# A change to a kernel

A Trainium2 kernel in Tile for eight cores. Each change is traced through the code before it is run; then its result is given, and at the end why.

## The inputs

From the reference program:

~~~python
kernel_name = 'mk_seq_postln_d1_jaxref_r4_88f30e'
~~~

The reference program's inputs, by name, type and shape, before any split over the cores:

~~~text
L0_attn_x: bfloat16 [16, 512, 256]
L0_attn_qkv_w: bfloat16 [768, 256]
L0_attn_proj_w: bfloat16 [256, 256]
L0_attn_proj_b: bfloat16 [256]
L0_attn_slopes: bfloat16 [16]
L0_ffn_routing_W: bfloat16 [8, 256]
L0_ffn_expert_bias: bfloat16 [8]
L0_ffn_sW1: bfloat16 [256, 128]
L0_ffn_sb1: bfloat16 [128]
L0_ffn_sW2: bfloat16 [128, 256]
L0_ffn_sb2: bfloat16 [256]
L0_ffn_rW1: bfloat16 [8, 256, 128]
L0_ffn_rb1: bfloat16 [8, 128]
L0_ffn_rW2: bfloat16 [8, 128, 256]
L0_ffn_rb2: bfloat16 [8, 256]
~~~

## The kernel

This version passes the check below.

~~~python
import math
import ml_dtypes
import numpy as np
from concourse import bass, mybir
from concourse.bass import MemoryType
BF = mybir.dt.bfloat16
F32 = mybir.dt.float32
ACT = mybir.ActivationFunctionType
ALU = mybir.AluOpType
AX = mybir.AxisListType
EXP_SET = "natural_log_exp_and_others"
SILU_SET = "silu_and_others"
GROUPS = [(0, 6), (6, 5), (11, 5)]
GROUP_OF = [g for g, (_, n) in enumerate(GROUPS) for _ in range(n)]
KR = 96
KA = 101
def input_shard_spec():
    return {"L0_attn_x": (("core_a", "core_b", "hbm"), None, None)}
def _constants():
    bf = ml_dtypes.bfloat16
    ident = np.eye(128, dtype=np.float32)
    perm = np.zeros((128, 128), np.float32)
    for j in range(128):
        base, d = j // 16 * 16, j % 16
        perm[base + (d + 8) % 16, j] = 1.0
    inv = (1.0 / 10000.0 ** (np.arange(0, 16, 2, dtype=np.float32) / np.float32(16))).astype(np.float32)
    ang = (np.arange(512, dtype=np.float32)[:, None] * inv[None, :]).astype(np.float32)
    sin = np.tile(np.sin(ang), (1, 2)).T
    cos = np.tile(np.cos(ang), (1, 2)).T
    sgn = np.where(np.arange(16) < 8, -1.0, 1.0)[:, None]
    cost = np.tile(cos, (8, 1))
    sint = np.tile(sin * sgn, (8, 1))
    dist = np.minimum(np.arange(128)[:, None] - np.arange(128)[None, :], 0).astype(np.float32)
    c128 = np.concatenate([ident, perm, cost, sint, dist], axis=1).astype(bf)
    k = np.arange(512)
    krow = np.stack([k % 128, k // 128 * 128, np.ones(512), np.ones(512), np.ones(512)])
    krow = np.tile(krow[:, None, :], (1, 6, 1)).reshape(5, 6 * 512).astype(bf)
    qpos = np.tile(k[None, :].astype(np.float32), (16, 1))
    return np.ascontiguousarray(c128), np.ascontiguousarray(krow), np.ascontiguousarray(qpos)
def kernel(tc, ins, outs):
    nc = tc.nc
    x_in = ins["L0_attn_x"]
    out = outs[0]
    c128_np, krow_np, qpos_np = _constants()
    c128_d = nc.inline_tensor(c128_np, name="c128")
    krow_d = nc.inline_tensor(krow_np, name="krow")
    qpos_d = nc.inline_tensor(qpos_np, name="qpos")
    groups = [list(range(8))]
    with (
        tc.tile_pool(name="const", bufs=1) as cp,
        tc.tile_pool(name="big", bufs=1) as bp,
        tc.tile_pool(name="work", bufs=2) as wp,
        tc.tile_pool(name="dram", bufs=1, space=MemoryType.DRAM) as dp,
        tc.tile_pool(name="ppool", bufs=5) as pp,
        tc.tile_pool(name="ps", bufs=2, space=MemoryType.PSUM) as ps_s,
        tc.tile_pool(name="po", bufs=1, space=MemoryType.PSUM) as ps_o,
        tc.tile_pool(name="ph", bufs=2, space=MemoryType.PSUM) as ps_h,
        tc.tile_pool(name="py", bufs=1, space=MemoryType.PSUM) as ps_y,
        nc.allow_low_precision(reason="bf16 activations"),
        tc.manual_schedule(engines={mybir.EngineType.PE, mybir.EngineType.Activation}),
    ):
        c128 = cp.tile([128, 1408], BF, name="c128t")
        nc.sync.dma_start(out=c128[:], in_=c128_d[:, :])
        ident, perm = c128[:, 0:128], c128[:, 128:256]
        cs_tab = c128[:, 256:1280].rearrange("p (t n) -> p t n", t=2)
        dist = c128[:, 1280:1408]
        xs = bp.tile([128, 8, 256], BF, name="xs")
        xv = x_in[:, :, :].flatten_outer_dims().rearrange("(t p) c -> p t c", p=128)
        nc.scalar.dma_start(out=xs[:, 0:4, :], in_=xv[:, 0:4, :])
        wn = bp.tile([128, 6, 256], BF, name="wn")
        wv = ins["L0_attn_qkv_w"][:, :].rearrange("(t p) c -> p t c", p=128)
        nc.gpsimd.dma_start(out=wn[:, 0:4, :], in_=wv[:, 0:4, :])
        slb = cp.tile([128, 16], BF, name="slb")
        nc.sync.dma_start(out=slb[:], in_=ins["L0_attn_slopes"][:].unsqueeze(0).to_broadcast([128, 16]))
        sl16 = cp.tile([16, 1], BF, name="sl16")
        nc.sync.dma_start(out=sl16[:], in_=ins["L0_attn_slopes"][:].unsqueeze(1))
        qpos = cp.tile([16, 512], F32, name="qpost")
        nc.sync.dma_start(out=qpos[:], in_=qpos_d[:, :])
        kt = bp.tile([128, 2, 3, 512], BF, name="kt")
        nc.scalar.dma_start(out=kt[KR:KA, :, :, :], in_=krow_d[:, :].rearrange("r (b g n) -> r b g n", b=2, g=3))
        nc.scalar.dma_start(out=wn[:, 4:6, :], in_=wv[:, 4:6, :])
        nc.sync.dma_start(out=xs[:, 4:8, :], in_=xv[:, 4:8, :])
        pwn = bp.tile([128, 2, 256], BF, name="pwn")
        nc.sync.dma_start(out=pwn[:], in_=ins["L0_attn_proj_w"][:, :].rearrange("(t p) c -> p t c", p=128))
        pbb = bp.tile([128, 256], BF, name="pbb")
        nc.sync.dma_start(out=pbb[:], in_=ins["L0_attn_proj_b"][:].unsqueeze(0).to_broadcast([128, 256]))
        rwn = cp.tile([8, 256], BF, name="rwn")
        nc.sync.dma_start(out=rwn[:], in_=ins["L0_ffn_routing_W"][:, :])
        ebb = cp.tile([128, 8], BF, name="ebb")
        nc.sync.dma_start(out=ebb[:], in_=ins["L0_ffn_expert_bias"][:].unsqueeze(0).to_broadcast([128, 8]))
        w1 = bp.tile([128, 9, 2, 128], BF, name="w1")
        for e in range(8):
            nc.sync.dma_start(out=w1[:, e, :, :], in_=ins["L0_ffn_rW1"][e, :, :].rearrange("(t p) h -> p t h", p=128))
        nc.sync.dma_start(out=w1[:, 8, :, :], in_=ins["L0_ffn_sW1"][:, :].rearrange("(t p) h -> p t h", p=128))
        w2 = bp.tile([128, 9, 256], BF, name="w2")
        nc.sync.dma_start(out=w2[:, 0:8, :], in_=ins["L0_ffn_rW2"][:, :, :].rearrange("e h d -> h e d"))
        nc.sync.dma_start(out=w2[:, 8, :], in_=ins["L0_ffn_sW2"][:, :])
        b1n = cp.tile([9, 128], BF, name="b1n")
        nc.sync.dma_start(out=b1n[0:8, :], in_=ins["L0_ffn_rb1"][:, :])
        nc.sync.dma_start(out=b1n[8:9, :], in_=ins["L0_ffn_sb1"][:].unsqueeze(0))
        b2 = cp.tile([9, 256], BF, name="b2")
        nc.sync.dma_start(out=b2[0:8, :], in_=ins["L0_ffn_rb2"][:, :])
        nc.sync.dma_start(out=b2[8:9, :], in_=ins["L0_ffn_sb2"][:].unsqueeze(0))
        nc.scalar.preload_act_table_set(EXP_SET)
        qm = bp.tile([128, 16, 1024], BF, name="qm")
        for b in range(2):
            for h0 in range(0, 16, 4):
                nc.gpsimd.memset(qm[0:KR, h0 : h0 + 4, b * 512 : b * 512 + 512].bitcast(mybir.dt.uint32), 0)
        sl8 = cp.tile([128, 16], F32, name="sl8")
        nc.vector.tensor_scalar(sl8[:], slb[:], 8.0, None, op0=ALU.mult)
        c16 = cp.tile([16, 1], F32, name="c16")
        nc.vector.tensor_scalar(c16[:], sl16[:], 32.0, None, op0=ALU.mult)
        cq = cp.tile([16, 512], F32, name="cq")
        arow = cp.tile([16, 5, 512], BF, name="arow")
        nc.vector.tensor_scalar(cq[:], qpos[:], 0.0, c16[:], op0=ALU.mult, op1=ALU.add)
        nc.vector.tensor_copy(arow[:, 0, :], cq[:])
        nc.vector.tensor_copy(arow[:, 1, :], cq[:])
        nc.vector.tensor_scalar(cq[:], qpos[:], c16[:], -1.0, op0=ALU.mult, op1=ALU.mult)
        for i in range(2, 5):
            nc.vector.tensor_copy(arow[:, i, :], cq[:])
            if i < 4:
                nc.vector.tensor_sub(cq[:], cq[:], arow[:, i, :])
        arow_d = dp.tile([16, 5, 512], BF, name="arow_d")
        nc.sync.dma_start(out=arow_d[:], in_=arow[:])
        for b in range(2):
            nc.sync.dma_start(
                out=qm[KR:KA, :, b * 512 : b * 512 + 512], in_=arow_d[:].rearrange("h r n -> r h n")
            )
        edec = bp.tile([128, 16, 128], BF, name="edec")
        vt = bp.tile([128, 8, 16, 17], BF, name="vt")
        nc.vector.memset(vt[:, :, :, 16:17], 1.0)
        cT = bp.tile([9, 4, 256], BF, name="cT")
        nc.vector.memset(cT[:], 1.0)
        wT = bp.tile([128, 2, 1024], BF, name="wT")
        xT = bp.tile([128, 2, 2, 512], BF, name="xT")
        vpT = bp.tile([128, 2, 2, 256], BF, name="vpT")
        def xpose8(dst, srcs, engine):
            t = ps_s.tile([128, 1024], BF, name="s")
            for i, (src, idm) in enumerate(srcs):
                nc.tensor.transpose(t[:, i * 128 : (i + 1) * 128], src, idm)
            if engine == "act":
                nc.scalar.copy(dst, t[:].rearrange("p (a n) -> p a n", a=2))
            else:
                nc.vector.tensor_copy(dst, t[:].rearrange("p (a n) -> p a n", a=2))
        def cchunk(t, cc):
            return t[:, cc * 128 : (cc + 1) * 128]
        def w_pose(half, engine):
            srcs = []
            for cc in range(2):
                for t in (half, 2 + half):
                    for idm in (ident, perm):
                        srcs.append((cchunk(wn[:, t, :], cc), idm))
            xpose8(wT[:, :, half * 512 : half * 512 + 512], srcs, engine)
        def x_pose(b, engine):
            srcs = [(cchunk(xs[:, b * 4 + t, :], cc), ident) for cc in range(2) for t in range(4)]
            xpose8(xT[:, b, :, :], srcs, engine)
        def vp_pose(engine):
            srcs = []
            for w, base in ((wn, 4), (pwn, 0)):
                for cc in range(2):
                    for t in range(2):
                        srcs.append((cchunk(w[:, base + t, :], cc), ident))
            xpose8(vpT[:].rearrange("p a c n -> p a (c n)"), srcs, engine)
        x_pose(0, "act")
        w_pose(0, "dve")
        def rope(b, half, which, pool):
            tmp = wp.tile([128, 2, 512], BF, name="ropetmp")
            if pool == "s":
                t = ps_s.tile([128, 2, 512], F32, name="s")
                parts = [t[:, 0, :], t[:, 1, :]]
            else:
                parts = None
            for r in range(2):
                if parts is None:
                    dst = ps_h.tile([128, 512], F32, name="h")[:]
                else:
                    dst = parts[r]
                col = half * 512 + which * 256 + r * 128
                for cc in range(2):
                    nc.tensor.matmul(
                        dst, lhsT=wT[:, cc, col : col + 128], rhs=xT[:, b, cc, :], start=cc == 0, stop=cc == 1
                    )
                if parts is None:
                    nc.vector.tensor_mul(tmp[:, r, :], dst, cs_tab[:, r, :])
                    yield
            if parts is not None:
                nc.vector.tensor_mul(tmp[:], t[:], cs_tab)
            dense = wp.tile([128, 512], BF, name="dense", bufs=4)
            nc.vector.tensor_add(dense[:], tmp[:, 0, :], tmp[:, 1, :])
            h_lo, h_hi = half * 8, half * 8 + 8
            for g, (g0, n) in enumerate(GROUPS):
                a, z = max(g0, h_lo), min(g0 + n, h_hi)
                if a >= z:
                    continue
                if which == 1:
                    nc.sync.dma_start(
                        out=kt[(a - g0) * 16 : (z - g0) * 16, b, g, :], in_=dense[(a - h_lo) * 16 : (z - h_lo) * 16, :]
                    )
                else:
                    for h in range(a, z):
                        eng = nc.sync if h % 2 == 0 else nc.gpsimd
                        eng.dma_start(
                            out=qm[(h - g0) * 16 : (h - g0) * 16 + 16, h, b * 512 : b * 512 + 512],
                            in_=dense[(h - h_lo) * 16 : (h - h_lo) * 16 + 16, :],
                        )
            yield
        for b in range(2):
            for g, (g0, n) in enumerate(GROUPS):
                if n < 6:
                    nc.gpsimd.memset(kt[64:KR, b, g, :].bitcast(mybir.dt.uint32), 0)
        def vproj(b, pair):
            t = ps_h.tile([128, 2, 256], F32, name="h")
            for i in range(2):
                tok = pair * 2 + i
                for cc in range(2):
                    nc.tensor.matmul(
                        t[:, i, :],
                        lhsT=xT[:, b, cc, tok * 128 : tok * 128 + 128],
                        rhs=vpT[:, 0, cc, :],
                        start=cc == 0,
                        stop=cc == 1,
                    )
            nc.vector.tensor_copy(
                vt[:, b * 4 + pair * 2 : b * 4 + pair * 2 + 2, :, 0:16],
                t[:].rearrange("p t (h d) -> p t h d", h=16),
            )
            yield
        def run(gen):
            for _ in gen:
                pass
        run(rope(0, 0, 1, "s"))
        run(rope(0, 0, 0, "s"))
        w_pose(1, "act")
        vp_pose("act")
        run(rope(0, 1, 1, "s"))
        run(rope(0, 1, 0, "s"))
        for h in range(16):
            nc.scalar.activation(edec[:, h, :], dist, ACT.Exp, scale=sl8[:, h : h + 1])
        run(vproj(0, 0))
        run(vproj(0, 1))
        x_pose(1, "dve")
        xb = bp.tile([128, 8, 256], BF, name="xb")
        for t in range(8):
            nc.gpsimd.tensor_add(xb[:, t, :], xs[:, t, :], pbb[:])
        rwT = cp.tile([128, 2, 8], BF, name="rwT")
        b1T = cp.tile([128, 9], F32, name="b1T")
        def small_pose():
            t = ps_h.tile([128, 512], BF, name="h")
            for cc in range(2):
                nc.tensor.transpose(t[:, cc * 8 : cc * 8 + 8], cchunk(rwn[:], cc), ident[0:8, 0:8])
            nc.tensor.transpose(t[:, 16:25], b1n[:], ident[0:9, 0:9])
            nc.vector.tensor_copy(rwT[:], t[:, 0:16].rearrange("p (c e) -> p c e", c=2))
            nc.vector.tensor_copy(b1T[:], t[:, 16:25])
            yield
        units = [(b, j) for b in range(2) for j in (0, 2)]
        p_tiles = {}
        pv_tiles = {}
        o_tiles = {}
        def scores(n):
            u, h = divmod(n, 16)
            b, j0 = units[u]
            g = GROUP_OF[h]
            q0 = b * 512 + j0 * 128
            s = ps_s.tile([128, 4, 256], F32, name="s")
            for kb in range(4):
                def mm(rows, c0, c1):
                    nc.tensor.matmul(
                        s[:, kb, c0:c1],
                        lhsT=kt[0:rows, b, g, kb * 128 : kb * 128 + 128],
                        rhs=qm[0:rows, h, q0 + c0 : q0 + c1],
                        start=True,
                        stop=True,
                    )
                if kb < j0:
                    mm(KA, 0, 256)
                elif kb == j0:
                    mm(KR, 0, 128)
                    mm(KA, 128, 256)
                else:
                    mm(KR, 0, 256)
            p = pp.tile([128, 1280], BF, name="p")
            nc.scalar.activation(p[:, 0:1024], s[:].rearrange("p k q -> p (k q)"), ACT.Exp, scale=0.25)
            d = p[:, j0 * 256 : j0 * 256 + 768].rearrange("p (a n) -> p a n", a=2)[:, :, 0:128]
            nc.gpsimd.tensor_mul(d, d, edec[:, h, :].unsqueeze(1).to_broadcast([128, 2, 128]))
            p_tiles[n] = p
        def pv(n):
            u, h = divmod(n, 16)
            b, j0 = units[u]
            p = p_tiles.pop(n)
            hb, hi = divmod(h, 8)
            if hi == 0:
                pv_tiles[u] = ps_o.tile([128, 2, 8, 17], F32, name="o")
            o = pv_tiles[u]
            for jq in range(2):
                for kb in range(4):
                    nc.tensor.matmul(
                        o[:, jq, hi, :],
                        lhsT=p[:, kb * 256 + jq * 128 : kb * 256 + jq * 128 + 128],
                        rhs=vt[:, b * 4 + kb, h, :],
                        start=kb == 0,
                        stop=kb == 3,
                    )
            if hi == 7:
                if hb == 0:
                    o_tiles[u] = wp.tile([128, 2, 256], BF, name="osb")
                r = wp.tile([128, 2, 8], F32, name="rsum")
                nc.vector.reciprocal(r[:], o[:, :, :, 16])
                nc.vector.tensor_mul(
                    o_tiles[u][:, :, hb * 128 : hb * 128 + 128].rearrange("p j (h d) -> p j h d", h=8),
                    o[:, :, :, 0:16],
                    r[:].unsqueeze(3).to_broadcast([128, 2, 8, 16]),
                )
        st = {}
        eps = cp.tile([128, 1], F32, name="eps")
        nc.vector.memset(eps[:], 1e-5)
        def layernorm_stats(y, tag):
            mv = wp.tile([128, 2, 2], F32, name="mv" + tag)
            for t in range(2):
                stats = wp.tile([128, 6], F32, name="bst" + tag)
                nc.vector.bn_stats(stats[:], y[:, t, :])
                nc.vector.bn_aggr(mv[:, t, :], stats[:])
            return mv
        def layernorm_rstd(mv, tag):
            rstd = wp.tile([128, 2], F32, name="rstd" + tag)
            nc.scalar.activation(rstd[:], mv[:, :, 1], ACT.Ln, bias=eps[:])
            nc.scalar.activation(rstd[:], rstd[:], ACT.Exp, scale=-0.5)
            return rstd
        def layernorm_apply(dst, y, mv, rstd):
            for t in range(2):
                nc.vector.tensor_scalar(
                    dst[:, t, :], y[:, t, :], mv[:, t, 0:1], rstd[:, t : t + 1], op0=ALU.subtract, op1=ALU.mult
                )
        def post(u, tail=False):
            b, j0 = units[u]
            t0 = b * 4 + j0
            osb = o_tiles[u]
            ot = ps_h.tile([128, 2, 256], BF, name="h")
            for cc in range(2):
                for t in range(2):
                    nc.tensor.transpose(ot[:, cc, t * 128 : t * 128 + 128], cchunk(osb[:, t, :], cc), ident)
            osT = wp.tile([128, 2, 256], BF, name="osT")
            nc.vector.tensor_copy(osT[:], ot[:])
            yield
            y = ps_y.tile([128, 2, 256], F32, name="y")
            nc.tensor.matmul(y[:], lhsT=ident, rhs=xb[:, t0 : t0 + 2, :], start=True, stop=False)
            for t in range(2):
                for cc in range(2):
                    nc.tensor.matmul(
                        y[:, t, :],
                        lhsT=osT[:, cc, t * 128 : t * 128 + 128],
                        rhs=vpT[:, 1, cc, :],
                        start=False,
                        stop=t == 1 and cc == 1,
                    )
            mv = layernorm_stats(y, "a")
            yield
            rstd = layernorm_rstd(mv, "a")
            x1 = wp.tile([128, 2, 256], BF, name="x1")
            layernorm_apply(x1, y, mv, rstd)
            yield
            xt = ps_h.tile([128, 2, 256], BF, name="h")
            for cc in range(2):
                for t in range(2):
                    nc.tensor.transpose(xt[:, cc, t * 128 : t * 128 + 128], cchunk(x1[:, t, :], cc), ident)
            x1T = wp.tile([128, 2, 256], BF, name="x1T")
            nc.vector.tensor_copy(x1T[:], xt[:])
            yield
            lg_ps = ps_h.tile([128, 2, 8], F32, name="h")
            for t in range(2):
                for cc in range(2):
                    nc.tensor.matmul(
                        lg_ps[:, t, :],
                        lhsT=x1T[:, cc, t * 128 : t * 128 + 128],
                        rhs=rwT[:, cc, :],
                        start=cc == 0,
                        stop=cc == 1,
                    )
            lg = wp.tile([128, 2, 8], F32, name="lg")
            nc.vector.tensor_add(lg[:], lg_ps[:], ebb[:].unsqueeze(1).to_broadcast([128, 2, 8]))
            ab = wp.tile([128, 2, 8], F32, name="ab")
            nc.vector.scalar_tensor_tensor(ab[:], lg[:], -1.0, lg[:], op0=ALU.mult, op1=ALU.min)
            yield
            sp = wp.tile([128, 2, 8], F32, name="sp")
            nc.scalar.activation(sp[:], ab[:], ACT.Exp)
            nc.scalar.activation(sp[:], sp[:], ACT.Ln, bias=1.0)
            nc.vector.scalar_tensor_tensor(sp[:], lg[:], 0.0, sp[:], op0=ALU.max, op1=ALU.add)
            yield
            av = wp.tile([128, 2, 8], F32, name="av")
            nc.scalar.activation(av[:], sp[:], ACT.Ln)
            nc.scalar.activation(av[:], av[:], ACT.Exp, scale=0.5)
            cw = wp.tile([128, 2, 8], BF, name="cw")
            for t in range(2):
                mx = wp.tile([128, 8], F32, name="mx")
                nc.vector.max(mx[:], lg[:, t, :])
                nc.vector.scalar_tensor_tensor(
                    cw[:, t, :], lg[:, t, :], mx[:, 1:2], av[:, t, :], op0=ALU.is_ge, op1=ALU.mult
                )
            yield
            yield
            ct_ps = ps_h.tile([8, 256], BF, name="h")
            for t in range(2):
                nc.tensor.transpose(ct_ps[:, t * 128 : t * 128 + 128], cw[:, t, :], ident)
            nc.vector.tensor_copy(cT[0:8, u, :], ct_ps[:])
            yield
            y = ps_y.tile([128, 2, 256], F32, name="y")
            nc.tensor.matmul(y[:], lhsT=ident, rhs=x1[:], start=True, stop=False)
            for t in range(2):
                nc.tensor.matmul(
                    y[:, t, :], lhsT=cT[:, u, t * 128 : t * 128 + 128], rhs=b2[:], start=False, stop=False
                )
            nc.scalar.preload_act_table_set(SILU_SET)
            gs = {}
            def hidden(e):
                hp = ps_h.tile([128, 2, 256], F32, name="h")
                for cc in range(2):
                    nc.tensor.matmul(
                        hp[:, 0, :], lhsT=w1[:, e, cc, :], rhs=x1T[:, cc, :], start=cc == 0, stop=cc == 1
                    )
                if e < 8:
                    for t in range(2):
                        nc.tensor.matmul(
                            hp[:, 1, t * 128 : t * 128 + 128],
                            lhsT=cw[:, t, e : e + 1].to_broadcast([128, 128]),
                            rhs=ident,
                            start=True,
                            stop=True,
                        )
                hs = wp.tile([128, 256], BF, name="hs", bufs=4)
                nc.scalar.activation(hs[:], hp[:, 0, :], ACT.Silu, bias=b1T[:, e : e + 1])
                if e < 8:
                    g = wp.tile([128, 256], BF, name="g", bufs=4)
                    nc.vector.tensor_mul(g[:], hs[:], hp[:, 1, :])
                else:
                    g = hs
                gs[e] = g
            def second(e):
                g = gs.pop(e)
                for t in range(2):
                    nc.tensor.matmul(
                        y[:, t, :], lhsT=g[:, t * 128 : t * 128 + 128], rhs=w2[:, e, :], start=False, stop=e == 7 and t == 1
                    )
            order = [8, 0, 1, 2, 3, 4, 5, 6, 7]
            for i, e in enumerate(order):
                hidden(e)
                if i >= 2:
                    second(order[i - 2])
            second(order[7])
            second(order[8])
            nc.scalar.preload_act_table_set(EXP_SET)
            yield
            mv = layernorm_stats(y, "b")
            yield
            rstd = layernorm_rstd(mv, "b")
            res = wp.tile([128, 2, 256], BF, name="res")
            layernorm_apply(res, y, mv, rstd)
            every = bp.tile([128, 8, 512], BF, name=f"every{u}")
            with tc.collective(replica_groups=groups, shared_outs=[every[:]], sems=1) as cc:
                (recv,) = cc.sems
                inc = cc.remote_dma_broadcast_einops(
                    every[:],
                    res[:].rearrange("p t c -> p (t c)"),
                    remote_sem=recv,
                    repeat="R p f -> S p R f",
                )
                cc.wait_inc(recv, inc, acquire=[every[:]])
            for t in range(2):
                ov = out[:, :, :].rearrange("(r b) (j p) c -> b j p r c", b=2, p=128)[b, j0 + t]
                nc.sync.dma_start(out=ov, in_=every[:, :, t * 256 : t * 256 + 256])
            yield
        def chain(*gens):
            for g in gens:
                yield from g
        def fill_b1():
            yield from small_pose()
            for half in range(2):
                yield from rope(1, half, 1, "h")
                yield from rope(1, half, 0, "h")
            yield from vproj(1, 0)
            yield from vproj(1, 1)
        fillers = []
        LAG = 2
        N = 64
        for n in range(N):
            if n == 1:
                fillers.append(fill_b1())
            if n >= 16 and n % 16 == LAG:
                fillers.append(post(n // 16 - 1))
            scores(n)
            for f in list(fillers):
                if next(f, "end") == "end":
                    fillers.remove(f)
            if n >= LAG:
                pv(n - LAG)
        for n in range(N - LAG, N):
            pv(n)
        for f in fillers:
            run(f)
        run(post(3))
~~~

## The check

Each version is built for the chip and then run in the instruction-level simulator with its race detector on. The run must end, and the outputs must be finite and agree with the reference within bounds. A version can fail by a data race, a semaphore race, a deadlock, NaN or inf, wrong values, a read of memory that it has not written, or a refusal by the build. The simulator fills memory that was never written with NaN and refuses most reads of bytes that still belong to an earlier tile. Tile gives a tile its slot at its first write; tiles of one tag take their slots in the order in which the code first writes them, while other ready work may be reordered; a deadlock over slots is found when the kernel is built.

## Change 1, to the kernel above

~~~diff
--- before.py
+++ after.py
@@ -13,7 +13,6 @@
 GROUPS = [(0, 6), (6, 5), (11, 5)]
 GROUP_OF = [g for g, (_, n) in enumerate(GROUPS) for _ in range(n)]
 KR = 96
-KA = 101
 def input_shard_spec():
     return {"L0_attn_x": (("core_a", "core_b", "hbm"), None, None)}
 def _constants():
@@ -31,20 +30,28 @@
     cost = np.tile(cos, (8, 1))
     sint = np.tile(sin * sgn, (8, 1))
     dist = np.minimum(np.arange(128)[:, None] - np.arange(128)[None, :], 0).astype(np.float32)
-    c128 = np.concatenate([ident, perm, cost, sint, dist], axis=1).astype(bf)
+    hmask = np.zeros((128, 16), np.float32)
+    amask = np.zeros((128, 16), np.float32)
+    amask[KR : KR + 11] = 1.0
+    for g0, n in GROUPS:
+        for i in range(n):
+            hmask[i * 16 : i * 16 + 16, g0 + i] = 1.0
     k = np.arange(512)
-    krow = np.stack([k % 128, k // 128 * 128, np.ones(512), np.ones(512), np.ones(512)])
-    krow = np.tile(krow[:, None, :], (1, 6, 1)).reshape(5, 6 * 512).astype(bf)
-    qpos = np.tile(k[None, :].astype(np.float32), (16, 1))
-    return np.ascontiguousarray(c128), np.ascontiguousarray(krow), np.ascontiguousarray(qpos)
+    krow = np.zeros((32, 512), np.float32)
+    krow[0] = k % 128
+    krow[1] = k // 128 * 128
+    krow[2:11] = 1.0
+    qrow = np.zeros((32, 512), np.float32)
+    qrow[0:2] = 1.0
+    for i in range(9):
+        qrow[2 + i] = -(2.0**i) * (k >> i & 1)
+    pack = lambda *a: np.ascontiguousarray(np.concatenate(a, axis=1).astype(bf))
+    return pack(ident, perm), pack(cost, sint), pack(dist, hmask, amask), pack(krow, qrow)
 def kernel(tc, ins, outs):
     nc = tc.nc
     x_in = ins["L0_attn_x"]
     out = outs[0]
-    c128_np, krow_np, qpos_np = _constants()
-    c128_d = nc.inline_tensor(c128_np, name="c128")
-    krow_d = nc.inline_tensor(krow_np, name="krow")
-    qpos_d = nc.inline_tensor(qpos_np, name="qpos")
+    consts = [nc.inline_tensor(a, name=f"const{i}") for i, a in enumerate(_constants())]
     groups = [list(range(8))]
     with (
         tc.tile_pool(name="const", bufs=1) as cp,
@@ -59,26 +66,30 @@
         nc.allow_low_precision(reason="bf16 activations"),
         tc.manual_schedule(engines={mybir.EngineType.PE, mybir.EngineType.Activation}),
     ):
-        c128 = cp.tile([128, 1408], BF, name="c128t")
-        nc.sync.dma_start(out=c128[:], in_=c128_d[:, :])
-        ident, perm = c128[:, 0:128], c128[:, 128:256]
-        cs_tab = c128[:, 256:1280].rearrange("p (t n) -> p t n", t=2)
-        dist = c128[:, 1280:1408]
+        idp = cp.tile([128, 256], BF, name="idp")
+        nc.sync.dma_start(out=idp[:], in_=consts[0][:, :])
+        ident, perm = idp[:, 0:128], idp[:, 128:256]
         xs = bp.tile([128, 8, 256], BF, name="xs")
         xv = x_in[:, :, :].flatten_outer_dims().rearrange("(t p) c -> p t c", p=128)
         nc.scalar.dma_start(out=xs[:, 0:4, :], in_=xv[:, 0:4, :])
         wn = bp.tile([128, 6, 256], BF, name="wn")
         wv = ins["L0_attn_qkv_w"][:, :].rearrange("(t p) c -> p t c", p=128)
-        nc.gpsimd.dma_start(out=wn[:, 0:4, :], in_=wv[:, 0:4, :])
+        nc.sync.dma_start(out=wn[:, 0:4:2, :], in_=wv[:, 0:4:2, :])
+        cst = cp.tile([128, 2, 512], BF, name="cst")
+        nc.sync.dma_start(out=cst[:], in_=consts[1][:, :].rearrange("p (t n) -> p t n", t=2))
+        nc.scalar.dma_start(out=wn[:, 4:6, :], in_=wv[:, 4:6, :])
+        dm = cp.tile([128, 160], BF, name="dm")
+        nc.sync.dma_start(out=dm[:], in_=consts[2][:, :])
+        dist, hmask, amask = dm[:, 0:128], dm[:, 128:144], dm[:, 144:160]
         slb = cp.tile([128, 16], BF, name="slb")
-        nc.sync.dma_start(out=slb[:], in_=ins["L0_attn_slopes"][:].unsqueeze(0).to_broadcast([128, 16]))
-        sl16 = cp.tile([16, 1], BF, name="sl16")
-        nc.sync.dma_start(out=sl16[:], in_=ins["L0_attn_slopes"][:].unsqueeze(1))
-        qpos = cp.tile([16, 512], F32, name="qpost")
-        nc.sync.dma_start(out=qpos[:], in_=qpos_d[:, :])
-        kt = bp.tile([128, 2, 3, 512], BF, name="kt")
-        nc.scalar.dma_start(out=kt[KR:KA, :, :, :], in_=krow_d[:, :].rearrange("r (b g n) -> r b g n", b=2, g=3))
-        nc.scalar.dma_start(out=wn[:, 4:6, :], in_=wv[:, 4:6, :])
+        nc.scalar.dma_start(out=slb[:], in_=ins["L0_attn_slopes"][:].unsqueeze(0).to_broadcast([128, 16]))
+        nc.sync.dma_start(out=wn[:, 1:4:2, :], in_=wv[:, 1:4:2, :])
+        kt = bp.tile([128, 2, 2, 3, 512], BF, name="kt")
+        qg = bp.tile([128, 2, 3, 512], BF, name="qg")
+        kq = consts[3][:, :].rearrange("r (t n) -> r t n", t=2)
+        for b in range(2):
+            nc.gpsimd.dma_start(out=kt[KR:128, 1, b, :, :], in_=kq[:, 0:1, :].to_broadcast([32, 3, 512]))
+            nc.gpsimd.dma_start(out=qg[KR:128, b, :, :], in_=kq[:, 1:2, :].to_broadcast([32, 3, 512]))
         nc.sync.dma_start(out=xs[:, 4:8, :], in_=xv[:, 4:8, :])
         pwn = bp.tile([128, 2, 256], BF, name="pwn")
         nc.sync.dma_start(out=pwn[:], in_=ins["L0_attn_proj_w"][:, :].rearrange("(t p) c -> p t c", p=128))
@@ -103,111 +114,115 @@
         nc.sync.dma_start(out=b2[8:9, :], in_=ins["L0_ffn_sb2"][:].unsqueeze(0))
         nc.scalar.preload_act_table_set(EXP_SET)
         qm = bp.tile([128, 16, 1024], BF, name="qm")
+        U32 = mybir.dt.uint32
+        warm = cp.tile([128, 512], BF, name="warm")
+        nc.vector.memset(warm[:], 0.0)
         for b in range(2):
-            for h0 in range(0, 16, 4):
-                nc.gpsimd.memset(qm[0:KR, h0 : h0 + 4, b * 512 : b * 512 + 512].bitcast(mybir.dt.uint32), 0)
+            nc.gpsimd.memset(kt[KR:128, 0, b, :, :].bitcast(U32), 0)
+            nc.gpsimd.memset(kt[64:KR, :, b, 1:3, :].bitcast(U32), 0)
+            nc.gpsimd.memset(qg[64:KR, b, 1:3, :].bitcast(U32), 0)
         sl8 = cp.tile([128, 16], F32, name="sl8")
         nc.vector.tensor_scalar(sl8[:], slb[:], 8.0, None, op0=ALU.mult)
-        c16 = cp.tile([16, 1], F32, name="c16")
-        nc.vector.tensor_scalar(c16[:], sl16[:], 32.0, None, op0=ALU.mult)
-        cq = cp.tile([16, 512], F32, name="cq")
-        arow = cp.tile([16, 5, 512], BF, name="arow")
-        nc.vector.tensor_scalar(cq[:], qpos[:], 0.0, c16[:], op0=ALU.mult, op1=ALU.add)
-        nc.vector.tensor_copy(arow[:, 0, :], cq[:])
-        nc.vector.tensor_copy(arow[:, 1, :], cq[:])
-        nc.vector.tensor_scalar(cq[:], qpos[:], c16[:], -1.0, op0=ALU.mult, op1=ALU.mult)
-        for i in range(2, 5):
-            nc.vector.tensor_copy(arow[:, i, :], cq[:])
-            if i < 4:
-                nc.vector.tensor_sub(cq[:], cq[:], arow[:, i, :])
-        arow_d = dp.tile([16, 5, 512], BF, name="arow_d")
-        nc.sync.dma_start(out=arow_d[:], in_=arow[:])
-        for b in range(2):
-            nc.sync.dma_start(
-                out=qm[KR:KA, :, b * 512 : b * 512 + 512], in_=arow_d[:].rearrange("h r n -> r h n")
-            )
+        sv = cp.tile([128, 16], F32, name="sv")
+        nc.vector.scalar_tensor_tensor(sv[:], slb[:], 32.0, amask, op0=ALU.mult, op1=ALU.mult)
+        nc.vector.tensor_add(sv[:], sv[:], hmask)
         edec = bp.tile([128, 16, 128], BF, name="edec")
         vt = bp.tile([128, 8, 16, 17], BF, name="vt")
         nc.vector.memset(vt[:, :, :, 16:17], 1.0)
         cT = bp.tile([9, 4, 256], BF, name="cT")
         nc.vector.memset(cT[:], 1.0)
-        wT = bp.tile([128, 2, 1024], BF, name="wT")
+        wT = bp.tile([128, 2, 4, 256], BF, name="wT")
         xT = bp.tile([128, 2, 2, 512], BF, name="xT")
         vpT = bp.tile([128, 2, 2, 256], BF, name="vpT")
-        def xpose8(dst, srcs, engine):
-            t = ps_s.tile([128, 1024], BF, name="s")
+        wps = ps_h.tile([128, 512], F32, name="h")
+        for i in range(9):
+            nc.tensor.matmul(wps[:], lhsT=warm[:, 0:128], rhs=warm[:], start=True, stop=True)
+        def xpose8(dst, srcs, engine, pool=None, name="s"):
+            t = (pool or ps_s).tile([128, 1024], BF, name=name)
             for i, (src, idm) in enumerate(srcs):
                 nc.tensor.transpose(t[:, i * 128 : (i + 1) * 128], src, idm)
-            if engine == "act":
-                nc.scalar.copy(dst, t[:].rearrange("p (a n) -> p a n", a=2))
-            else:
-                nc.vector.tensor_copy(dst, t[:].rearrange("p (a n) -> p a n", a=2))
+            for i, d in enumerate(dst):
+                e = engine if engine != "both" else ("act" if i % 2 == 0 else "dve")
+                w = 1024 // len(dst)
+                src = t[:, i * w : (i + 1) * w]
+                if len(d.shape) == 3:
+                    src = src.rearrange("p (a n) -> p a n", a=d.shape[1])
+                if e == "act":
+                    nc.scalar.copy(d, src)
+                else:
+                    nc.vector.tensor_copy(d, src)
         def cchunk(t, cc):
             return t[:, cc * 128 : (cc + 1) * 128]
-        def w_pose(half, engine):
+        def w_pose(half, engine, **kw):
             srcs = []
             for cc in range(2):
                 for t in (half, 2 + half):
                     for idm in (ident, perm):
                         srcs.append((cchunk(wn[:, t, :], cc), idm))
-            xpose8(wT[:, :, half * 512 : half * 512 + 512], srcs, engine)
-        def x_pose(b, engine):
+            xpose8([wT[:, cc, :, half * 128 : half * 128 + 128] for cc in range(2)], srcs, engine, **kw)
+        def x_pose(b, engine, **kw):
             srcs = [(cchunk(xs[:, b * 4 + t, :], cc), ident) for cc in range(2) for t in range(4)]
-            xpose8(xT[:, b, :, :], srcs, engine)
-        def vp_pose(engine):
+            xpose8([xT[:, b, cc, :] for cc in range(2)], srcs, engine, **kw)
+        def vp_pose(engine, **kw):
             srcs = []
             for w, base in ((wn, 4), (pwn, 0)):
                 for cc in range(2):
                     for t in range(2):
                         srcs.append((cchunk(w[:, base + t, :], cc), ident))
-            xpose8(vpT[:].rearrange("p a c n -> p a (c n)"), srcs, engine)
-        x_pose(0, "act")
-        w_pose(0, "dve")
-        def rope(b, half, which, pool):
+            xpose8([vpT[:, a, :, :].rearrange("p c n -> p (c n)") for a in range(2)], srcs, engine, **kw)
+        x_pose(0, "both")
+        w_pose(0, "both")
+        def rope(b, g, which, pool, lo=0, hi=512):
+            g0, n = GROUPS[g]
+            R = n * 16
+            w = hi - lo
             tmp = wp.tile([128, 2, 512], BF, name="ropetmp")
+            parts = None
             if pool == "s":
                 t = ps_s.tile([128, 2, 512], F32, name="s")
-                parts = [t[:, 0, :], t[:, 1, :]]
+                parts = [t[0:R, r, 0:w] for r in range(2)]
+            for r in range(2):
+                dst = parts[r] if parts else ps_h.tile([128, 512], F32, name="h")[0:R, 0:w]
+                for cc in range(2):
+                    nc.tensor.matmul(
+                        dst,
+                        lhsT=wT[:, cc, which * 2 + r, g0 * 16 : g0 * 16 + R],
+                        rhs=xT[:, b, cc, lo:hi],
+                        start=cc == 0,
+                        stop=cc == 1,
+                    )
+                if not parts:
+                    nc.vector.tensor_mul(tmp[0:R, r, 0:w], dst, cst[0:R, r, lo:hi])
+                    yield
+            if parts:
+                nc.vector.tensor_mul(tmp[0:R, :, 0:w], t[0:R, :, 0:w], cst[0:R, :, lo:hi])
+            a0, a1 = tmp[0:R, 0, 0:w], tmp[0:R, 1, 0:w]
+            if which == 1:
+                nc.vector.tensor_add(kt[0:R, 0, b, g, lo:hi], a0, a1)
+                if parts:
+                    nc.vector.tensor_add(kt[0:R, 1, b, g, lo:hi], a0, a1)
+                else:
+                    nc.gpsimd.tensor_copy(kt[0:R, 1, b, g, lo:hi], kt[0:R, 0, b, g, lo:hi])
             else:
-                parts = None
-            for r in range(2):
-                if parts is None:
-                    dst = ps_h.tile([128, 512], F32, name="h")[:]
-                else:
-                    dst = parts[r]
-                col = half * 512 + which * 256 + r * 128
-                for cc in range(2):
-                    nc.tensor.matmul(
-                        dst, lhsT=wT[:, cc, col : col + 128], rhs=xT[:, b, cc, :], start=cc == 0, stop=cc == 1
-                    )
-                if parts is None:
-                    nc.vector.tensor_mul(tmp[:, r, :], dst, cs_tab[:, r, :])
+                nc.vector.tensor_add(qg[0:R, b, g, lo:hi], a0, a1)
+            yield
+        def qmask(b, h, lo=0, hi=512):
+            nc.vector.tensor_scalar(
+                qm[:, h, b * 512 + lo : b * 512 + hi],
+                qg[:, b, GROUP_OF[h], lo:hi],
+                sv[:, h : h + 1],
+                None,
+                op0=ALU.mult,
+            )
+        def group(b, g, pool="h"):
+            yield from rope(b, g, 1, pool)
+            yield from rope(b, g, 0, pool)
+            g0, n = GROUPS[g]
+            for h in range(g0, g0 + n):
+                qmask(b, h)
+                if (h - g0) % 2:
                     yield
-            if parts is not None:
-                nc.vector.tensor_mul(tmp[:], t[:], cs_tab)
-            dense = wp.tile([128, 512], BF, name="dense", bufs=4)
-            nc.vector.tensor_add(dense[:], tmp[:, 0, :], tmp[:, 1, :])
-            h_lo, h_hi = half * 8, half * 8 + 8
-            for g, (g0, n) in enumerate(GROUPS):
-                a, z = max(g0, h_lo), min(g0 + n, h_hi)
-                if a >= z:
-                    continue
-                if which == 1:
-                    nc.sync.dma_start(
-                        out=kt[(a - g0) * 16 : (z - g0) * 16, b, g, :], in_=dense[(a - h_lo) * 16 : (z - h_lo) * 16, :]
-                    )
-                else:
-                    for h in range(a, z):
-                        eng = nc.sync if h % 2 == 0 else nc.gpsimd
-                        eng.dma_start(
-                            out=qm[(h - g0) * 16 : (h - g0) * 16 + 16, h, b * 512 : b * 512 + 512],
-                            in_=dense[(h - h_lo) * 16 : (h - h_lo) * 16 + 16, :],
-                        )
-            yield
-        for b in range(2):
-            for g, (g0, n) in enumerate(GROUPS):
-                if n < 6:
-                    nc.gpsimd.memset(kt[64:KR, b, g, :].bitcast(mybir.dt.uint32), 0)
+            yield
         def vproj(b, pair):
             t = ps_h.tile([128, 2, 256], F32, name="h")
             for i in range(2):
@@ -229,16 +244,32 @@
             for _ in gen:
                 pass
         run(rope(0, 0, 1, "s"))
-        run(rope(0, 0, 0, "s"))
-        w_pose(1, "act")
-        vp_pose("act")
-        run(rope(0, 1, 1, "s"))
-        run(rope(0, 1, 0, "s"))
+        run(rope(0, 0, 0, "s", 0, 256))
+        for h in range(2):
+            qmask(0, h, 0, 256)
         for h in range(16):
             nc.scalar.activation(edec[:, h, :], dist, ACT.Exp, scale=sl8[:, h : h + 1])
-        run(vproj(0, 0))
-        run(vproj(0, 1))
-        x_pose(1, "dve")
+        def startup():
+            vp_pose("dve", pool=ps_h, name="h")
+            yield from vproj(0, 0)
+            for h in range(2, 6):
+                qmask(0, h, 0, 256)
+            yield from vproj(0, 1)
+            w_pose(1, "dve", pool=ps_h, name="h")
+            yield from group(0, 1)
+            yield from group(0, 2)
+            yield from rope(0, 0, 0, "h", 256, 512)
+            for h in range(6):
+                qmask(0, h, 256, 512)
+                if h % 2:
+                    yield
+            x_pose(1, "dve", pool=ps_h, name="h")
+            yield
+            yield from small_pose()
+            for g in range(3):
+                yield from group(1, g)
+            yield from vproj(1, 0)
+            yield from vproj(1, 1)
         xb = bp.tile([128, 8, 256], BF, name="xb")
         for t in range(8):
             nc.gpsimd.tensor_add(xb[:, t, :], xs[:, t, :], pbb[:])
@@ -263,21 +294,21 @@
             q0 = b * 512 + j0 * 128
             s = ps_s.tile([128, 4, 256], F32, name="s")
             for kb in range(4):
-                def mm(rows, c0, c1):
+                def mm(biased, c0, c1):
                     nc.tensor.matmul(
                         s[:, kb, c0:c1],
-                        lhsT=kt[0:rows, b, g, kb * 128 : kb * 128 + 128],
-                        rhs=qm[0:rows, h, q0 + c0 : q0 + c1],
+                        lhsT=kt[:, biased, b, g, kb * 128 : kb * 128 + 128],
+                        rhs=qm[:, h, q0 + c0 : q0 + c1],
                         start=True,
                         stop=True,
                     )
                 if kb < j0:
-                    mm(KA, 0, 256)
+                    mm(1, 0, 256)
                 elif kb == j0:
-                    mm(KR, 0, 128)
-                    mm(KA, 128, 256)
+                    mm(0, 0, 128)
+                    mm(1, 128, 256)
                 else:
-                    mm(KR, 0, 256)
+                    mm(0, 0, 256)
             p = pp.tile([128, 1280], BF, name="p")
             nc.scalar.activation(p[:, 0:1024], s[:].rearrange("p k q -> p (k q)"), ACT.Exp, scale=0.25)
             d = p[:, j0 * 256 : j0 * 256 + 768].rearrange("p (a n) -> p a n", a=2)[:, :, 0:128]
@@ -470,19 +501,12 @@
         def chain(*gens):
             for g in gens:
                 yield from g
-        def fill_b1():
-            yield from small_pose()
-            for half in range(2):
-                yield from rope(1, half, 1, "h")
-                yield from rope(1, half, 0, "h")
-            yield from vproj(1, 0)
-            yield from vproj(1, 1)
         fillers = []
         LAG = 2
         N = 64
         for n in range(N):
-            if n == 1:
-                fillers.append(fill_b1())
+            if n == 0:
+                fillers.append(startup())
             if n >= 16 and n % 16 == LAG:
                 fillers.append(post(n // 16 - 1))
             scores(n)
~~~

### Trace

1. Hunks, in order.
 - `KA` is dropped. `_constants` now returns four packs: ident/perm, cos/sin, dist/hmask/amask, krow/qrow.
 - The DMAs now load `idp`, `cst`, `dm`, `wn` in strided halves, `kt` as [128,2,2,3,512] and a new `qg` [128,2,3,512]. Rows 96:128 of `kt[:,1]` and `qg` come from `consts[3]`.
 - The `qm` memsets, the `arow` chain and the `qm[KR:KA]` DMAs go away. New: `warm`, the `kt[KR:128, 0]` and `qg` memsets, `sv`, nine warm-up matmuls into `wps` (tag `h`), and a new `wT` layout.
 - `rope` works per group and writes `kt`/`qg` directly. `qmask` fills `qm[:, h, ...]` as `qg * sv`. `group` chains k, q and the masks.
 - Only part of group 0 of batch 0 is prepared up front. The rest moves into the generator `startup()`.
 - `scores` contracts over 128 rows and picks `kt[:, biased, ...]`.
 - `fill_b1` is removed. `startup()` is appended at `n == 0`.

2. Constants. The contracted rows 96..106 hold k%128, k//128*128 and nine ones against 1, 1 and -(2^i)·bit_i(q), so they sum to k - q. `sv` holds 32·slope there through `amask`, and `scale=0.25` makes that 8·slope, the factor in `sl8`. Each entry is a bf16 slope times a power of two, hence exact in bf16. Rows 107:128 are zero on both sides. The bias is right.

3. Are all 128 rows of `kt` written for group 0?
 - Rows 0:96 come from `nc.vector.tensor_add(kt[0:R, 0, b, g, lo:hi], a0, a1)` with R = 96, and for index 1 from its twin in batch 0 and from the GpSimd copy in batch 1.
 - Rows 96:128 come from the memset for index 0 and the DMA for index 1.
 - For groups 1 and 2, R = 80, and rows 80:96 come from `kt[64:KR, :, b, 1:3, :]`, whose rows 64:80 are overwritten later.
 No row is left over once `rope` has run for the group.

4. The `wT` layout. `srcs` gives, per cc, q·ident, q·perm, k·ident, k·perm; `a=d.shape[1]` is 4. `which * 2 + r` indexes the same order. Group 0 uses columns 0:96, inside half 0, which `w_pose(0, "both")` fills. Group 1 uses 96:176 and needs half 1, which `startup` transposes before `group(0, 1)`. `cst` rows repeat every 16, and each group starts at a multiple of 16.

5. PSUM. `s` takes 4 KiB × 2 bufs = 4 banks, `o` 1088 bytes = 1, `h` 2, `y` 1: eight in all. `vp_pose` on tag `h` uses 1024 bf16 = 2 KiB, one bank. `wps` is [128,512] fp32, also one bank. SBUF gains about 6 KiB in `kt` and 6 KiB in `qg`, and loses `dense`, `arow` and others, so growth is small.

6. Operand rules. The memsets start at partitions 64 and 96 and touch only SBUF. The GpSimd copy is SBUF to SBUF; the PSUM products stay on VectorE, which agrees with the Trainium skill's PSUM page, where GpSimd has no PSUM access. `sv[:, h : h + 1]` is an fp32 [P,1] scalar. Nothing illegal here.

7. With the `qm` memsets gone, who writes `qm[:, h, ...]` before `scores` reads it? Before the loop the only writers are
 `for h in range(2): qmask(0, h, 0, 256)`,
 so heads 0 and 1, columns 0:256. All other heads depend on `startup`. The loop body runs `scores(n)` first and then `next(f, "end")` exactly once per filler, so each trip advances `startup` by one yield.

8. First trips by hand.
 - n=0: scores(0) reads head 0. Then `vp_pose` and vproj(0,0), stopping at its yield.
 - n=1: scores(1) reads head 1. Then `qmask` for heads 2..5, columns 0:256, and vproj(0,1), yield.
 - n=2: scores(2) reads head 2, written at n=1; pv(0) has all four `vt` blocks. Then `w_pose(1)` and `rope(0,1,1,"h")` with r=0, yield.
 - n=3: r=1, yield.
 - n=4: the adds and copy into `kt[...,0,1,:]`, yield.
 - n=5: `rope(0,1,0,"h")` with r=0, yield.
 - n=6: scores(6) comes first.

9. Does scores(6) find its operand? Here h=6 and `GROUP_OF[6]` = 1, and j0=0. The moving operand is `qm[:, 6, 0:256]` (128-column pieces for kb=0). The `kt` group 1 blocks exist since n=4. For head 6, the q rope still needs r=1 (n=6, after the scores), the add into `qg` (n=7), and `qmask(0, 6)` only at n=8. The read is therefore coded two trips before the first write of those bytes.

10. Can scheduling close it? The dependency tracker follows the order of the code: a read traced before the write makes the later `qmask` wait for the matmul, not the reverse. PE is also held in written order by `manual_schedule`. No earlier instruction writes `qm[:, 6]`; `warm` is a different tile, and the memset that formerly zeroed `qm` is removed. The gap stays open on every schedule.

11. Remaining places. Later trips are worse. `group(0,1)` ends at n=10, its final yield, so `group(0,2)` starts its k rope at n=11, while scores(11) already reads group 2 rows of `kt` and head 11 of `qm`. The masks for columns 256:512 come after `group(0,2)`, past n=16, yet unit 1 reads `qm[:, 0, 256:512]` at n=16. These repeat the same fault. `small_pose` is defined before the generator runs, so no name is missing.

12. Weighing. Layout, bias, banks and operand rules hold. The certain and earliest fault is scores(6) reading `qm[:, 6, 0:256]`, never written at that point; the fill is NaN, so the exponentials would carry it onward, but the unwritten read is met first. The forecast is a failure by a read of unwritten memory, with NaN as the form it would take if the read itself is let through.

Verdict before the run: it reads memory that it has not written, or goes out of bounds (chance of passing: 3 in 100).

### Result

The version read memory that it had not written, or went out of bounds.

~~~text
concourse.bass_interp.WorkerFailure: Worker process crashed during simulation: 1 (exit code 1), 2 (exit code 1), 3 (exit code 1), 4 (exit code 1), 5 (exit code 1), 6 (exit code 1), 7 (exit code 1), 8 (exit code 1)
Worker 1 raised RuntimeError: Attempt to read data for sbuf tensor qm_171 (id: 22) accessed memory that's uninitialized
(The other workers' errors are in this exception's `raised`, and on stderr.)
~~~

## Trying a fix

Step 9 found it, and step 11 its repeats. Worker 1 names `qm_171` (id 22), the tile `qm`: `scores(6)` reads head 6, columns 0:256, two trips before `qmask(0, 6)`. Workers 2 to 8 exited too. The generator must advance faster than one yield per trip.

~~~diff
--- before.py
+++ after.py
@@ -502,4 +502,8 @@
             for g in gens:
                 yield from g
+        def paired(gen):
+            for _ in gen:
+                next(gen, None)
+                yield
         fillers = []
         LAG = 2
@@ -507,5 +511,5 @@
         for n in range(N):
             if n == 0:
-                fillers.append(startup())
+                fillers.append(paired(startup()))
             if n >= 16 and n % 16 == LAG:
                 fillers.append(post(n // 16 - 1))
~~~

Two advances per trip give 2n before `scores(n)`. Heads 6, 11 and 0 of unit 1 need 9, 18 and 24; they get 12, 22 and 32. All 58 end in trip 28, before unit 2 at 32 and its `pv` at trip 34; `small_pose` precedes the posts. No `h` tile stays open across a yield and no space is added. The remaining risk is a hidden fault in the new layout or the Pool copies, which looks small. Chance of passing: 88 in 100.

The patched version passed the check.

The pass confirms that no read meets unwritten memory on the simulated path; it does not show which head was met first, and nothing was run on a chip. The patch cures the order and keeps the new layout. It gives up spread: the preparation ends by trip 28, and safety still rests on yield counts. "The generator must advance faster" is too strong: coding enough of the preparation before the loop would also serve. No other printed place needs mending.

## Why change 1 failed

A tile read coded before its write leaves the write to follow it, so neither dependencies nor scheduling can supply the bytes. That unwritten memory may as a rule not be read comes from the check and the message. Before the change, memsets and DMAs coded ahead of the loop filled these bytes for every head of batch 0. A chip would be harmed too (not run): the code multiplies whatever lies there into the scores, the softmax and the output.

The trace in hindsight. The forecast was right, by the true cause, and step 8's hand count of yields decided it.

Step 6 is false where it says "The memsets start at partitions 64 and 96": the added `nc.vector.memset(warm[:], 0.0)` starts at partition 0. Its verdict on legality stands. Step 8's "the adds and copy" at n=4 is loose: with pool `"h"` there is one add, then the GpSimd copy.

Step 11's further faults recount correctly: the group 2 k add is coded at n=13 against the read at n=11, and columns 256:512 of heads 0 to 5 are masked at n=23 to 25 against reads from n=16. Step 11 does not limit this to those heads, and there it is too wide: `group` masks all 512 columns of heads 6 to 15 at once, heads 6 to 10 already by n=10.

It also missed places. `post(0)` reads `rwT` at n=22, while `small_pose` is coded at n=27. Batch 1 is late as well: `scores(32)` reads head 0, masked at n=34, and `pv(32)` at n=34 reads `vt` blocks coded at n=56 and n=57. In the patched version `small_pose` is coded at n=13, those masks at n=17, and both `vproj` calls of batch 1 at n=28, so these are closed too. The message settles the tensor, not the head.

To carry over. When preparation moves into a generator that a loop advances, count the yields to each write, turn them into trips at the rate of advance, and compare with the trip that first reads those bytes. An initial fill coded earlier would only turn an unwritten read into a read of stale values.
